# A change to a kernel

A Trainium2 kernel in raw Bass for eight cores. Each change is traced through the code before it is run; then its result is given, and at the end why.

## The inputs

From the reference program:

~~~python
kernel_name = 'mk_seq_preln_d1_jaxref_1024_02a35d'
def setup_inputs(seed: int = 0):
    np.random.seed(seed)
    _w = jnp.asarray
    def _L0_attn_setup():
        import jax, jax.numpy as jnp
        import numpy as np
        import math
        D_KEY = 64
        D_VALUE = 64
        NUM_HEADS = 16
        D_MODEL = D_VALUE * NUM_HEADS
        key = jax.random.key(seed)
        ks = jax.random.split(key, 5)
        B, N = (2, 2048)
        s = 1.0 / math.sqrt(D_MODEL)
        return {'x': jax.random.normal(ks[0], (B, N, D_MODEL), dtype=jnp.float32), 'Wq': jax.random.normal(ks[1], (D_MODEL, D_KEY * NUM_HEADS), dtype=jnp.float32) * s, 'Wk': jax.random.normal(ks[2], (D_MODEL, D_KEY * NUM_HEADS), dtype=jnp.float32) * s, 'Wv': jax.random.normal(ks[3], (D_MODEL, D_MODEL), dtype=jnp.float32) * s, 'Wp': jax.random.normal(ks[4], (D_MODEL, D_MODEL), dtype=jnp.float32) * s}
    _L0_attn_in = _L0_attn_setup()
    def _L0_ffn_setup():
        import jax, jax.numpy as jnp
        import numpy as np
        D_MODEL = 1024
        key = jax.random.key(seed)
        k_x, k_w, k_a1, k_a2 = jax.random.split(key, 4)
        x = jax.random.normal(k_x, (4, 2048, D_MODEL), dtype=jnp.float32)
        weight = jax.random.normal(k_w, (D_MODEL, D_MODEL), dtype=jnp.float32) * 0.02
        aux_weight1 = jax.random.normal(k_a1, (D_MODEL, D_MODEL), dtype=jnp.float32) * 0.02
        aux_weight2 = jax.random.normal(k_a2, (D_MODEL, D_MODEL), dtype=jnp.float32) * 0.02
        bias = jnp.zeros((D_MODEL,), dtype=jnp.float32)
        return {'x': x, 'weight': weight, 'aux_weight1': aux_weight1, 'aux_weight2': aux_weight2, 'bias': bias}
    _L0_ffn_in = _L0_ffn_setup()
    _d = {
        "L0_attn_x": _L0_attn_in["x"],
        "L0_attn_Wq": _L0_attn_in["Wq"],
        "L0_attn_Wk": _L0_attn_in["Wk"],
        "L0_attn_Wv": _L0_attn_in["Wv"],
        "L0_attn_Wp": _L0_attn_in["Wp"],
        "L0_ffn_weight": _L0_ffn_in["weight"],
        "L0_ffn_aux_weight1": _L0_ffn_in["aux_weight1"],
        "L0_ffn_aux_weight2": _L0_ffn_in["aux_weight2"],
        "L0_ffn_bias": _L0_ffn_in["bias"],
    }
    _x0 = _d["L0_attn_x"]
    _d["L0_attn_x"] = jax.random.normal(jax.random.fold_in(jax.random.key(seed), 1), (8, 2048, 1024), dtype=_x0.dtype)
    del _x0
    return _d
~~~

## The kernel

This version passes the check below.

~~~python
import contextlib
from collections import deque
import numpy as np
import ml_dtypes
import concourse.bass as bass
import concourse.mybir as mybir
from concourse.bass_utils import run_bass_kernel_spmd
F32 = mybir.dt.float32
BF16 = mybir.dt.bfloat16
AF = mybir.ActivationFunctionType
ALU = mybir.AluOpType
AX = mybir.AxisListType
N = 2048
D = 1024
NT = N // 128
NK = D // 128
NP = 8
EPS = 1e-5
VW = 96
PW = 66
TA = 4 * PW
GA = TA + 128
QC = 256
NSLOT = 3
BATCH = 2
NPB = 4
NXN = 4
NCQ = N // QC
MPI = 1024 // (2 * QC)
NU = NT // MPI
NQT = QC // 128
NPV = (NQT + 1) // 2
NFILL = 8 - 2 * NSLOT - NPV
class Sem:
    def __init__(self, handle, step):
        self.h = handle
        self.step = step
        self.n = 0
    def inc(self, instr):
        instr.then_inc(self.h, self.step)
        self.n += self.step
        return (self, self.n)
def build_program():
    nc = bass.Bass("TRN2", target_bir_lowering=False)
    x_d = nc.dram_tensor("x", [N, D], F32, kind="ExternalInput").ap()
    wqkv_d = nc.dram_tensor("wqkv", [3, NP, 128, NK * 128], F32, kind="ExternalInput").ap()
    big_d = {}
    for wn in ("w1t", "w2", "w3", "wp"):
        big_d[wn] = nc.dram_tensor(wn, [128, NK * D], F32, kind="ExternalInput").ap()
    bias_d = nc.dram_tensor("bias", [1, D], F32, kind="ExternalInput").ap()
    identb_d = nc.dram_tensor("identb", [128, 128], BF16, kind="ExternalInput").ap()
    identf_d = nc.dram_tensor("identf", [128, 128], F32, kind="ExternalInput").ap()
    out_d = nc.dram_tensor("out", [N, D], F32, kind="ExternalOutput").ap()
    ctx = contextlib.ExitStack()
    E = ctx.enter_context
    with ctx:
        def sb(name, cols, dt):
            return E(nc.sbuf_tensor(name, [128, cols], dt))
        S = sb("S", NK * N, BF16)
        aoT = sb("aoT", NP * N, BF16)
        qT = [sb(f"qT{i}", N, BF16) for i in range(2)]
        kT = [sb(f"kT{i}", N, BF16) for i in range(2)]
        v = [sb(f"v{i}", NT * 2 * VW, BF16) for i in range(2)]
        P = [sb(f"P{i}", 1024, BF16) for i in range(NPB)]
        wsl = [[sb(f"w{n}{i}", NK * 128, BF16) for i in range(2)] for n in "qkv"]
        bufA = sb("bufA", NK * D, BF16)
        bufB = sb("bufB", NK * D, BF16)
        bufC = sb("bufC", NK * D, BF16)
        xs = sb("xs", 6 * D, F32)
        xn = [sb(f"xn{i}", D, BF16) for i in range(NXN)]
        ao = [sb(f"ao{i}", QC, BF16) for i in range(2)]
        sq = [sb(f"sq{i}", N, BF16) for i in range(2)]
        identb = sb("identb_sb", 128, BF16)
        identf = sb("identf_sb", 128, F32)
        onesb = sb("onesb", 1, BF16)
        sixteenth = sb("sixteenth", 128, F32)
        biasb = sb("biasb", D, F32)
        mhalf = sb("mhalf", 1, F32)
        st6 = [sb(f"st6_{i}", 12, F32) for i in range(4)]
        mv = sb("mv", 2 * NT, F32)
        ve = sb("ve", NT, F32)
        rs = sb("rs", NT, F32)
        rs1 = sb("rs1", NT, F32)
        nm = sb("nm", NT, F32)
        ngm = sb("ngm", NT, F32)
        mv2 = sb("mv2", 2 * NT, F32)
        ve2 = sb("ve2", NT, F32)
        rs2 = sb("rs2", NT, F32)
        nm2 = sb("nm2", NT, F32)
        gm = sb("gm", 2, F32)
        g2 = sb("g2", 1, F32)
        cb = [sb(f"cb{i}", 1, F32) for i in range(2)]
        rc = [sb(f"rc{i}", 2 * NQT, F32) for i in range(2)]
        S_k = S[:].rearrange("p (k n) -> p k n", k=NK)
        ao_k = aoT[:].rearrange("p (k n) -> p k n", k=NP)
        A_k = bufA[:].rearrange("p (k n) -> p k n", k=NK)
        B_k = bufB[:].rearrange("p (k n) -> p k n", k=NK)
        A_h = bufA[:].rearrange("p (h k n) -> p h k n", h=2, k=NK)
        B_e = bufB[:].rearrange("p (e k n) -> p e k n", e=NK, k=NK)
        C_k = bufC[:].rearrange("p (k n) -> p k n", k=NK)
        wsl_k = [[w[:].rearrange("p (k n) -> p k n", k=NK) for w in ws] for ws in wsl]
        v_h = [t[:].rearrange("p (g c) -> p g c", c=VW) for t in v]
        aoT_f = aoT[:].bitcast(F32)
        bufC_f = bufC[:].bitcast(F32)
        x_tile = [aoT_f[:, D * t:D * (t + 1)] for t in range(8)]
        x_tile += [xs[:, D * t:D * (t + 1)] for t in range(6)]
        x_tile += [bufC_f[:, D * t:D * (t + 1)] for t in range(2)]
        S_f = S[:].bitcast(F32)
        xn2T = [S[:, 1024 * i:1024 * (i + 1)].rearrange("p (k n) -> p k n", k=NK) for i in range(3)]
        th = [S_f[:, 2048 + 1024 * i:2048 + 1024 * (i + 1)] for i in range(3)]
        sc = [E(nc.psum_tensor(f"sc{i}", [128, 1024], F32)) for i in range(NSLOT)]
        pv = [E(nc.psum_tensor(f"pv{i}", [128, 512], F32)) for i in range(NPV)]
        fl = [E(nc.psum_tensor(f"fl{i}", [128, 512], F32)) for i in range(NFILL)]
        bank = []
        for t in sc:
            bank += [t[:, 0:512], t[:, 512:1024]]
        PV0 = len(bank)
        bank += [t[:] for t in pv]
        FL0 = len(bank)
        bank += [t[:] for t in fl]
        bank_b = [b.bitcast(BF16) for b in bank]
        bank_free = [None] * 8
        TE, VE, SE, SP, GP = nc.tensor, nc.vector, nc.scalar, nc.sync, nc.gpsimd
        def esem(name):
            return Sem(E(nc.semaphore(name)), 1)
        def dsem(name):
            return Sem(E(nc.semaphore(name)), 16)
        s_te, s_ve, s_se, s_gp = esem("s_te"), esem("s_ve"), esem("s_se"), esem("s_gp")
        d_c = dsem("d_c")
        d_b = dsem("d_b")
        d_x = [dsem(f"d_x{t}") for t in range(NT)]
        d_w = [[dsem(f"d_w{n}{i}") for i in range(2)] for n in "qkv"]
        d_A = [dsem(f"d_A{i}") for i in range(4)]
        d_B = [dsem(f"d_B{i}") for i in range(4)]
        d_C = [dsem(f"d_C{i}") for i in range(4)]
        d_o = [dsem(f"d_o{i}") for i in range(3)]
        waited = {}
        def need(eng, *tokens):
            for tok in tokens:
                if tok is None:
                    continue
                sem, n = tok
                if waited.get((eng, sem), 0) < n:
                    eng.wait_ge(sem.h, n)
                    waited[(eng, sem)] = n
        for t in range(NT):
            x_rows = x_d[128 * t:128 * (t + 1), :]
            d_x[t].inc(SP.dma_start(x_tile[t], x_rows))
        x_in = [(d_x[t], 16) for t in range(NT)]
        d_c.inc(SE.dma_start(identb[:], identb_d))
        const_in = d_c.inc(SE.dma_start(identf[:], identf_d))
        def load_slice(n, p):
            return d_w[n][p % 2].inc(GP.dma_start(wsl[n][p % 2][:], wqkv_d[n, p]))
        w_in = {}
        half_in = s_gp.inc(GP.memset(mhalf[:], -0.5))
        need(SE, half_in)
        s_se.inc(SE.activation(nm2[:, 0:1], mhalf[:, 0:1], AF.Identity))
        GP.memset(sixteenth[:], -1.0 / 16.0)
        GP.memset(onesb[:], 1.0)
        for i in range(2):
            gp_ones = s_gp.inc(GP.memset(v[i][:], 1.0))
        def load_quarter(dst, sems, wn, i, after):
            need(GP, *after)
            return sems[i].inc(GP.dma_start(dst[:, 2048 * i:2048 * (i + 1)], big_d[wn][:, 2048 * i:2048 * (i + 1)]))
        quarters = deque()
        ring = {"banks": list(range(8)), "i": 0}
        def next_bank():
            b = ring["banks"][ring["i"] % len(ring["banks"])]
            ring["i"] += 1
            need(TE, bank_free[b])
            return b
        S_in = [[] for _ in range(4)]
        k_in, q_in, v_in = {}, {}, {}
        proj_mm = {}
        sq_in = {}
        g_mm = {}
        def proj_mms(n, p, g, b):
            need(TE, w_in[(n, p)], *S_in[g])
            for k in range(NK):
                ins = TE.matmul(bank[b], wsl_k[n][p % 2][:, k, :], S_k[:, k, 512 * g:512 * (g + 1)],
                                start=(k == 0), stop=(k == NK - 1))
                if k < NK - 1:
                    yield 1
            proj_mm[(n, p)] = s_te.inc(ins)
        def evict_qk(n, p, g, b, eng, sem):
            dst = (qT, kT)[n][p % 2][:, 512 * g:512 * (g + 1)]
            need(eng, proj_mm[(n, p)], qk_done.get(p - 2))
            (q_in, k_in)[n][(p, g)] = bank_free[b] = sem.inc(
                SE.copy(dst, bank[b]) if eng is SE else VE.tensor_copy(dst, bank[b]))
        def square(n, p, g):
            src = (qT, kT)[n][p % 2][:, 512 * g:512 * (g + 1)]
            need(VE, (q_in, k_in)[n][(p, g)], g_mm.get((n, p - 1)))
            sq_in[(n, p, g)] = s_ve.inc(VE.tensor_mul(sq[n][:, 512 * g:512 * (g + 1)], src, src))
        soon = []
        def unit_k(p, g):
            b = next_bank()
            yield from proj_mms(1, p, g, b)
            evict_qk(1, p, g, b, VE, s_ve)
            soon.append(lambda: square(1, p, g))
        def unit_q(p, g):
            b = next_bank()
            yield from proj_mms(0, p, g, b)
            evict_qk(0, p, g, b, VE, s_ve)
            soon.append(lambda: square(0, p, g))
        def v_mms(p, g, b):
            need(TE, w_in[(2, p)], *S_in[g])
            for j in range(4):
                t = 4 * g + j
                for k in range(NK):
                    ins = TE.matmul(bank[b][:, 128 * j:128 * (j + 1)], S_k[:, k, 128 * t:128 * (t + 1)],
                                    wsl_k[2][p % 2][:, k, :], start=(k == 0), stop=(k == NK - 1),
                                    skip_group_check=True)
                    if (j, k) != (3, NK - 1):
                        yield 0.25
            proj_mm[(2, p)] = s_te.inc(ins)
        def evict_v(p, g, b, eng, sem):
            dst = v_h[p % 2][:, 8 * g:8 * (g + 1), 0:64]
            src = bank[b].rearrange("p (g c) -> p g c", c=64)
            need(eng, proj_mm[(2, p)], pv_done.get(p - 2), gp_ones)
            v_in[(p, g)] = bank_free[b] = sem.inc(
                SE.copy(dst, src) if eng is SE else VE.tensor_copy(dst, src))
        def unit_v(p, g):
            b = next_bank()
            yield from v_mms(p, g, b)
            evict_v(p, g, b, VE, s_ve)
        def run(unit):
            for _ in unit:
                pass
        g_in = {}
        cb_in = {}
        def guard1(p, b, own):
            for n in range(2):
                need(TE, gp_ones, bank_free[b], *[sq_in[(n, p, g)] for g in range(4)])
                for t in range(NT):
                    ins = TE.matmul(bank[b][:, GA + NT * n + t:GA + NT * n + t + 1],
                                    sq[n][:, 128 * t:128 * (t + 1)],
                                    onesb[:], start=own, stop=True, skip_group_check=True)
                g_mm[(n, p)] = s_te.inc(ins)
            def evict():
                need(VE, g_mm[(1, p)], g_in.get("gm_read"))
                g_in["gm"] = bank_free[b] = s_ve.inc(VE.tensor_reduce(
                    gm[:], bank[b][:, GA:GA + 2 * NT].rearrange("p (n t) -> p n t", n=2), AX.X, ALU.max))
            return evict
        def guard2(p, b, own):
            need(TE, g_in["gm"], const_in, bank_free[b])
            mm = g_in["gm_read"] = s_te.inc(TE.matmul(bank[b][0:2, TA:TA + 128], gm[:], identf[:],
                                                      start=own, stop=True, skip_group_check=True))
            def evict():
                need(VE, mm, g_in.get("g2_read"))
                m = g_in["g2"] = s_ve.inc(VE.reduce_max(g2[0:2, :], bank[b][0:2, TA:TA + 128], axis=AX.X))
                if not own:
                    need(VE, m)
                    m = s_ve.inc(VE.memset(bank[b][:, TA:TA + 128], 0.0))
                bank_free[b] = m
            return evict
        def guard3(p, b, own):
            need(TE, g_in["g2"], gp_ones, bank_free[b])
            mm = g_in["g2_read"] = s_te.inc(TE.matmul(bank[b][:, GA:GA + 1], sixteenth[0:2, :], g2[0:2, :],
                                                      start=own, stop=True, skip_group_check=True))
            def evict():
                need(VE, mm, exp_done.get(p - 2))
                cb_in[p] = bank_free[b] = s_ve.inc(VE.tensor_copy(cb[p % 2][:], bank[b][:, GA:GA + 1]))
            return evict
        fold = {"w12": [], "w123": {}}
        def unit_w12(e, ch):
            b = next_bank()
            assert A_in[(ch, 3)] and B_in[e | 1]
            for k in range(NK):
                need(TE, A_in[(ch, k // 2)], B_in[e | 1])
                ins = TE.matmul(bank[b], B_e[:, e, k, :], A_h[:, ch, k, :], start=(k == 0), stop=(k == NK - 1))
                if k < NK - 1:
                    yield 1
            fold["w12_mm"] = s_te.inc(ins)
            need(VE, fold["w12_mm"])
            fold["w12_in"] = bank_free[b] = s_ve.inc(
                VE.tensor_copy(C_k[:, e, 512 * ch:512 * (ch + 1)], bank[b]))
            if (e, ch) == (0, 0):
                for i in range(4):
                    quarters.append(lambda t, i=i: load_half_quarter(1, i, [fold["w12_mm"], t]))
            if (e, ch) == (NK - 1, 1):
                fold["w3_in"] = []
                for i in range(4):
                    quarters.append(lambda t, i=i: fold["w3_in"].append(
                        load_quarter(bufA, d_A, "w3", i, [fold["w12_mm"], t])))
        def unit_w123(ct, fh):
            b = next_bank()
            need(TE, fold["w12_in"])
            for k in range(NK):
                need(TE, fold["w3_in"][k // 2])
                ins = TE.matmul(bank[b], C_k[:, k, 128 * ct:128 * (ct + 1)],
                                A_k[:, k, 512 * fh:512 * (fh + 1)], start=(k == 0), stop=(k == NK - 1))
                if k < NK - 1:
                    yield 1
            fold["w123_mm"] = s_te.inc(ins)
            need(VE, fold["w123_mm"], fold["w12_mm"])
            fold["w123_in"] = bank_free[b] = s_ve.inc(
                VE.tensor_copy(B_k[:, ct, 512 * fh:512 * (fh + 1)], bank[b]))
            if (ct, fh) == (NK - 1, 1):
                fold["wp_in"] = []
                for i in range(4):
                    quarters.append(lambda t, i=i: fold["wp_in"].append(
                        load_quarter(bufC, d_C, "wp", i, [fold["w123_mm"], t])))
        qk_mm, exp_in, pv_mm = {}, {}, {}
        qk_done, exp_done, pv_done = {}, {}, {}
        norm_in, ao_mm, aoT_in = {}, {}, {}
        iters = [(p, c, u) for p in range(NP) for c in range(NCQ) for u in range(NU)]
        def emit_qk(t):
            p, c, u = iters[t]
            s = t % NSLOT
            need(TE, bank_free[2 * s], bank_free[2 * s + 1])
            need(TE, q_in[(p, (QC * c) // 512)])
            for i in range(MPI):
                m = MPI * u + i
                need(TE, k_in[(p, m // 4)])
                for h in range(2):
                    ins = TE.matmul(sc[s][:, 512 * h + QC * i:512 * h + QC * (i + 1)],
                                    kT[p % 2][64 * h:64 * (h + 1), 128 * m:128 * (m + 1)],
                                    qT[p % 2][64 * h:64 * (h + 1), QC * c:QC * (c + 1)],
                                    start=True, stop=True, tile_position=(64 * h, 0),
                                    skip_group_check=True)
            qk_mm[t] = s_te.inc(ins)
            qk_done[p] = qk_mm[t]
        def emit_exp(t):
            p, c, u = iters[t]
            s = t % NSLOT
            need(SE, qk_mm[t], cb_in[p], pv_mm.get(t - NPB))
            exp_in[t] = s_se.inc(SE.activation(P[t % NPB][:], sc[s][:], AF.Exp,
                                               bias=cb[p % 2][:], scale=0.125))
            bank_free[2 * s] = bank_free[2 * s + 1] = exp_done[p] = exp_in[t]
        def emit_pv(t):
            p, c, u = iters[t]
            need(TE, exp_in[t], bank_free[PV0])
            for i in range(MPI):
                m = MPI * u + i
                need(TE, v_in[(p, m // 4)])
                for qt in range(NQT):
                    for h in range(2):
                        col = PW * (qt * 2 + h)
                        off = 512 * h + QC * i + 128 * qt
                        ins = TE.matmul(bank[PV0][:, col:col + 65],
                                        P[t % NPB][:, off:off + 128],
                                        v[p % 2][:, VW * (2 * m + h):VW * (2 * m + h) + 65],
                                        start=(u == 0 and i == 0 and qt == 0 and h == 0),
                                        stop=(u == NU - 1 and i == MPI - 1), skip_group_check=True)
            pv_mm[t] = s_te.inc(ins)
            pv_done[p] = pv_mm[t]
        def emit_norm(p, c):
            i = (p * NCQ + c) % 2
            nb = 2 * NQT
            need(VE, pv_done[p], norm_in.get((p * NCQ + c) - 2))
            sums = bank[PV0][:, 0:PW * nb].rearrange("p (g c) -> p g c", c=PW)
            m = s_ve.inc(VE.reciprocal(rc[i][:], sums[:, :, 64]))
            need(VE, m, ao_mm.get((p * NCQ + c) - 2))
            norm_in[p * NCQ + c] = bank_free[PV0] = s_ve.inc(VE.tensor_tensor(
                ao[i][:].rearrange("p (g c) -> p g c", c=64), sums[:, :, 0:64],
                rc[i][:].unsqueeze(2).to_broadcast([128, nb, 64]), ALU.mult))
        def turn_half(p, c, qt):
            i = (p * NCQ + c) % 2
            area = bank[PV0][:, TA:TA + 128]
            need(TE, norm_in[p * NCQ + c], const_in, bank_free[PV0])
            mm = ao_mm[p * NCQ + c] = s_te.inc(TE.matmul(area, ao[i][:, 128 * qt:128 * (qt + 1)], identb[:],
                                                         start=False, stop=True, skip_group_check=True))
            need(VE, mm)
            m = aoT_in[(p, c)] = s_ve.inc(VE.tensor_copy(
                ao_k[:, p, QC * c + 128 * qt:QC * c + 128 * (qt + 1)], area))
            if qt < NQT - 1:
                need(VE, m)
                m = s_ve.inc(VE.memset(area, 0.0))
            bank_free[PV0] = m
        def turn_last(p, c, b):
            i = (p * NCQ + c) % 2
            need(TE, norm_in[p * NCQ + c], const_in)
            for qt in range(NQT):
                ins = TE.transpose(bank_b[b][:, 128 * qt:128 * (qt + 1)],
                                   ao[i][:, 128 * qt:128 * (qt + 1)], identb[:])
            mm = ao_mm[p * NCQ + c] = s_te.inc(ins)
            need(VE, mm)
            aoT_in[(p, c)] = bank_free[b] = s_ve.inc(
                VE.tensor_copy(ao_k[:, p, QC * c:QC * (c + 1)], bank_b[b][:, 0:QC]))
        xr = {}
        x1_in, add_done, x2_in, xn2_in, t2_mm, xn2T_in, ff_mm, tanh_in, th_in, out_in = ({} for _ in range(10))
        xn_read = {}
        wp_add = {}
        stage = {"tail": False}
        late = []
        norm_later = []
        def scalar_soon(thunk):
            if stage["tail"]:
                thunk()
            else:
                late.append(thunk)
        def reload(t):
            need(SP, add_done.get(t - 6), xn_in[8 + t % 6])
            xr[t] = d_x[t].inc(SP.dma_start(xs[:, D * (t % 6):D * (t % 6 + 1)], x_d[128 * t:128 * (t + 1), :]))
        def x1_tile(t):
            return xs[:, D * (t % 6):D * (t % 6 + 1)]
        def emit_base(t):
            need(GP, xr[t], rs1_in)
            x1_in[t] = s_gp.inc(GP.tensor_scalar(x1_tile(t), x1_tile(t), rs1[:, t:t + 1], nm[:, t:t + 1],
                                                 ALU.mult, ALU.add))
        early = {}
        def wp_mms(t, fh, b, ks):
            for k in ks:
                ins = TE.matmul(bank[b], ao_k[:, k, 128 * t:128 * (t + 1)],
                                C_k[:, k, 512 * fh:512 * (fh + 1)], start=(k == ks[0]), stop=(k == ks[-1]))
                if k != ks[-1]:
                    yield 1
            mm = s_te.inc(ins)
            need(VE, mm, x1_in[t], early.get((t, fh)))
            xh = x1_tile(t)[:, 512 * fh:512 * (fh + 1)]
            wp_add[(t, fh)] = bank_free[b] = s_ve.inc(VE.tensor_add(xh, xh, bank[b]))
        def unit_wp_early(t, fh):
            b = next_bank()
            need(TE, *fold["wp_in"], aoT_in[(NP - 2, (128 * t) // QC)])
            yield from wp_mms(t, fh, b, range(NP - 1))
            early[(t, fh)] = wp_add[(t, fh)]
        def unit_wp(t, fh):
            b = next_bank()
            need(TE, *fold["wp_in"], aoT_in[(NP - 1, (128 * t) // QC)])
            yield from wp_mms(t, fh, b, range(NP - 1, NP) if (t, fh) in early else range(NP))
            if stage["tail"]:
                x1_stats(t, fh)
            else:
                soon.append(lambda: x1_stats(t, fh))
        def x1_stats(t, fh):
            need(VE, wp_add[(t, fh)])
            st = st6[t % 4]
            m = s_ve.inc(VE.bn_stats(st[:, 6 * fh:6 * (fh + 1)], x1_tile(t)[:, 512 * fh:512 * (fh + 1)]))
            if fh == 1:
                need(VE, m)
                m = s_ve.inc(VE.bn_aggr(mv2[:, 2 * t:2 * t + 2], st[:]))
                need(VE, m)
                m = s_ve.inc(VE.tensor_scalar(ve2[:, t:t + 1], mv2[:, 2 * t + 1:2 * t + 2], EPS, None, ALU.add))
                need(GP, m, gp_ones)
                m = s_gp.inc(GP.tensor_tensor(rs2[:, t:t + 1], ve2[:, t:t + 1], mhalf[:, 0:1], ALU.pow))
                need(GP, m)
                m = s_gp.inc(GP.tensor_scalar(nm2[:, t:t + 1], mv2[:, 2 * t:2 * t + 1], rs2[:, t:t + 1],
                                              -1.0, ALU.mult, ALU.mult))
                def normalise():
                    if stage["tail"]:
                        need(SE, m, xn_read.get(t - NXN), wp_add[(t, 1)])
                        xn2_in[t] = s_se.inc(SE.activation(xn[t % NXN][:], x1_tile(t), AF.Identity,
                                                           bias=nm2[:, t:t + 1], scale=rs2[:, t:t + 1]))
                    else:
                        need(GP, m, xn_read.get(t - NXN), wp_add[(t, 1)])
                        xn2_in[t] = s_gp.inc(GP.tensor_scalar(xn[t % NXN][:], x1_tile(t), rs2[:, t:t + 1],
                                                              nm2[:, t:t + 1], ALU.mult, ALU.add))
                if stage["tail"]:
                    norm_later.append(normalise)
                else:
                    normalise()
        def unit_t2(t):
            b = next_bank()
            need(TE, xn2_in[t])
            for k in range(NK):
                ins = TE.transpose(bank_b[b][:, 128 * k:128 * (k + 1)], xn[t % NXN][:, 128 * k:128 * (k + 1)],
                                   identb[:])
                if k < NK - 1:
                    yield 0.25
            xn_read[t] = s_te.inc(ins)
            eng, sem = (SE, s_se) if stage["tail"] else (VE, s_ve)
            need(eng, xn_read[t], ff_mm.get(t - 3), proj_mm[(0, NP - 1)], proj_mm[(1, NP - 1)],
                 proj_mm[(2, NP - 1)])
            dst, src = S[:, 1024 * (t % 3):1024 * (t % 3 + 1)], bank_b[b][:, 0:1024]
            xn2T_in[t] = bank_free[b] = sem.inc(SE.copy(dst, src) if stage["tail"] else VE.tensor_copy(dst, src))
        def last_tile():
            t = NT - 1
            sums = []
            def add_and_store(h, c0, w, m):
                need(VE, m)
                m = s_ve.inc(VE.tensor_add(h, h, x1_tile(t)[:, c0:c0 + w]))
                need(SP, m)
                d_o[t % 3].inc(SP.dma_start(out_d[128 * t:128 * (t + 1), c0:c0 + w], h))
            for c0, w in ((0, 512), (512, 256), (768, 256)):
                b = next_bank()
                need(TE, fold["w123_in"], xn2T_in[t])
                for k in range(NK):
                    ins = TE.matmul(bank[b][:, 0:w], xn2T[t % 3][:, k, :], B_k[:, k, c0:c0 + w],
                                    start=(k == 0), stop=(k == NK - 1))
                ff_mm[t] = s_te.inc(ins)
                need(VE, ff_mm[t], out_in.get(t - 3), bias_in)
                h = th[t % 3][:, c0:c0 + w]
                m = bank_free[b] = s_ve.inc(VE.tensor_add(h, bank[b][:, 0:w], biasb[:, c0:c0 + w]))
                need(SE, m)
                m = s_se.inc(SE.activation(h, h, AF.Tanh))
                sums.append((h, c0, w, m))
                if c0 == 768:
                    for args in sums:
                        add_and_store(*args)
            return
            yield
        def unit_ff(t, fh):
            b = next_bank()
            need(TE, fold["w123_in"], xn2T_in[t])
            for k in range(NK):
                ins = TE.matmul(bank[b], xn2T[t % 3][:, k, :], B_k[:, k, 512 * fh:512 * (fh + 1)],
                                start=(k == 0), stop=(k == NK - 1))
                if k < NK - 1:
                    yield 1
            ff_mm[t] = s_te.inc(ins)
            need(VE, ff_mm[t], out_in.get(t - 3), bias_in)
            h = th[t % 3][:, 512 * fh:512 * (fh + 1)]
            m0 = bank_free[b] = s_ve.inc(VE.tensor_add(h, bank[b], biasb[:, 512 * fh:512 * (fh + 1)]))
            def rest():
                need(SE, m0)
                m = s_se.inc(SE.activation(h, h, AF.Tanh))
                need(GP, m, wp_add[(t, fh)])
                add_done[t] = s_gp.inc(GP.tensor_add(h, h, x1_tile(t)[:, 512 * fh:512 * (fh + 1)]))
                if fh == 1:
                    need(SP, add_done[t])
                    out_in[t] = d_o[t % 3].inc(SP.dma_start(out_d[128 * t:128 * (t + 1), :], th[t % 3]))
                    if t + 6 < NT:
                        reload(t + 6)
            scalar_soon(rest)
        t1_mm = {}
        xn_in = {}
        xn1 = [xn[i] if i < NXN else P[i - NXN] for i in range(2 * NXN)]
        def ln1_tile(t):
            need(VE, x_in[t])
            st = st6[t % 4]
            for h in range(2):
                m = s_ve.inc(VE.bn_stats(st[:, 6 * h:6 * (h + 1)], x_tile[t][:, 512 * h:512 * (h + 1)]))
            need(VE, m)
            m = s_ve.inc(VE.bn_aggr(mv[:, 2 * t:2 * t + 2], st[:]))
            need(VE, m)
            s_ve.inc(VE.tensor_scalar(ngm[:, t:t + 1], mv[:, 2 * t:2 * t + 1], -1.0, None, ALU.mult))
            m = s_ve.inc(VE.tensor_scalar(ve[:, t:t + 1], mv[:, 2 * t + 1:2 * t + 2], EPS, None, ALU.add))
            need(GP, m, gp_ones)
            m = s_gp.inc(GP.tensor_tensor(rs[:, t:t + 1], ve[:, t:t + 1], mhalf[:, 0:1], ALU.pow))
            if t % 4 == 0:
                need(GP, m)
                nm_in[t] = s_gp.inc(GP.tensor_tensor(nm[:, t:t + 1], ngm[:, t:t + 1], rs[:, t:t + 1], ALU.mult))
                return
            eng, sem = (VE, s_ve) if t == NT - 1 else (GP, s_gp)
            need(eng, m, t1_mm.get(t - 2 * NXN))
            xn_in[t] = sem.inc(eng.tensor_scalar(xn1[t % (2 * NXN)][:], x_tile[t], ngm[:, t:t + 1],
                                                 rs[:, t:t + 1], ALU.add, ALU.mult))
        nm_in = {}
        def ln1_se(t):
            need(SE, nm_in[t], t1_mm.get(t - 2 * NXN))
            xn_in[t] = s_se.inc(SE.activation(xn1[t % (2 * NXN)][:], x_tile[t], AF.Identity,
                                              bias=nm[:, t:t + 1], scale=rs[:, t:t + 1]))
        def ln1_turn(t, eng, sem):
            b = next_bank()
            need(TE, xn_in[t], const_in)
            for k in range(NK):
                ins = TE.transpose(bank_b[b][:, 128 * k:128 * (k + 1)],
                                   xn1[t % (2 * NXN)][:, 128 * k:128 * (k + 1)], identb[:])
            t1_mm[t] = s_te.inc(ins)
            need(eng, t1_mm[t])
            dst = S_k[:, :, 128 * t:128 * (t + 1)]
            src = bank_b[b][:, 0:1024].rearrange("p (k n) -> p k n", k=NK)
            bank_free[b] = sem.inc(SE.copy(dst, src) if eng is SE else VE.tensor_copy(dst, src))
            S_in[t // 4].append(bank_free[b])
        def first_proj(n, p, g):
            b = next_bank()
            run(v_mms(p, g, b) if n == 2 else proj_mms(n, p, g, b))
            return b
        need(TE, const_in)
        for _ in range(20):
            TE.matmul(bank[7][:, 0:128], identb[:], identb[:], start=True, stop=True)
        need(GP, x_in[0])
        w_in[(1, 0)] = load_slice(1, 0)
        for t in range(4):
            ln1_tile(t)
            if t == 0:
                ln1_se(0)
            if t == 1:
                w_in[(0, 0)] = load_slice(0, 0)
            ln1_turn(t, SE, s_se)
            for _ in range((8, 12, 14, 8)[t]):
                TE.matmul(bank[7][:, 0:128], identb[:], identb[:], start=True, stop=True)
        w_in[(2, 0)] = load_slice(2, 0)
        for g in range(NT // 4 - 1):
            t0 = 4 * g + 4
            ln1_tile(t0)
            ln1_tile(t0 + 1)
            ln1_se(t0)
            bk = first_proj(1, 0, g)
            bq = first_proj(0, 0, g)
            evict_qk(1, 0, g, bk, SE, s_se)
            ln1_turn(t0, SE, s_se)
            evict_qk(0, 0, g, bq, SE, s_se)
            ln1_turn(t0 + 1, SE, s_se)
            ln1_tile(t0 + 2)
            ln1_tile(t0 + 3)
            if g == 0:
                w_in[(1, 1)] = load_slice(1, 1)
                ln1_turn(6, SE, s_se)
                ln1_turn(7, SE, s_se)
                evict_v(0, 0, first_proj(2, 0, 0), SE, s_se)
            elif g == 1:
                bv = first_proj(2, 0, 1)
                ln1_turn(10, SE, s_se)
                evict_v(0, 1, bv, SE, s_se)
                ln1_turn(11, SE, s_se)
                evict_qk(1, 1, 0, first_proj(1, 1, 0), SE, s_se)
            else:
                for h in range(3):
                    square(1, 0, h)
                    square(0, 0, h)
                ln1_turn(14, SE, s_se)
                bv = first_proj(2, 0, 2)
                ln1_turn(15, VE, s_ve)
                evict_v(0, 2, bv, SE, s_se)
                evict_qk(1, 1, 1, first_proj(1, 1, 1), SE, s_se)
        b = first_proj(1, 0, 3)
        evict_qk(1, 0, 3, b, VE, s_ve)
        square(1, 0, 3)
        b = first_proj(0, 0, 3)
        evict_qk(0, 0, 3, b, SE, s_se)
        square(0, 0, 3)
        evict_qk(1, 1, 2, first_proj(1, 1, 2), SE, s_se)
        ring["banks"] = [7, 4, 5, 6]
        ring["i"] = 0
        b = next_bank()
        values = v_mms(0, 3, b)
        for _ in range(8):
            next(values)
        guard1(0, next_bank(), True)()
        for t in range(BATCH):
            emit_qk(t)
        guard2(0, next_bank(), True)()
        for _ in range(8):
            next(values)
        guard3(0, next_bank(), True)()
        run(values)
        evict_v(0, 3, b, VE, s_ve)
        for g in range(3):
            square(1, 1, g)
        need(GP, x_in[NT - 1])
        for n in (0, 2):
            w_in[(n, 1)] = load_slice(n, 1)
        A_in, B_in = {}, {}
        def load_half_quarter(ch, i, after):
            need(GP, *after)
            c0 = 4096 * ch + 1024 * i
            A_in[(ch, i)] = d_A[i].inc(GP.dma_start(bufA[:, c0:c0 + 1024], big_d["w1t"][:, c0:c0 + 1024]))
        def load_columns(e, after):
            need(GP, *after)
            B_in[e] = d_B[e // 2].inc(GP.dma_start(bufB[:, 1024 * e:1024 * (e + 1)],
                                                   big_d["w2"][:, 1024 * e:1024 * (e + 1)]))
        for i in range(4):
            quarters.append(lambda t, i=i: load_half_quarter(0, i, [t]))
        for e in range(NK):
            quarters.append(lambda t, e=e: load_columns(e, [t]))
        need(VE, xn_in[NT - 4], xn_in[NT - 2])
        s_ve.inc(VE.tensor_mul(nm[:], ngm[:], rs[:]))
        rs1_in = s_ve.inc(VE.tensor_scalar(rs1[:], rs[:], 1.0, None, ALU.add))
        ring["banks"] = [FL0]
        units = deque()
        cur = []
        def advance(cost):
            while not cur and units:
                unit = units.popleft()
                c = next(unit, None)
                if c is not None:
                    cur.append(unit)
                    cost -= c
            while cur and cost > 0:
                c = next(cur[0], None)
                if c is None:
                    cur.pop()
                else:
                    cost -= c
        def finish():
            if cur:
                run(cur.pop())
        folds = deque()
        for j in range(16):
            folds.append(lambda j=j: unit_w12(j % NK, j // NK))
        for j in range(16):
            folds.append(lambda j=j: unit_w123(j // 2, j % 2))
        N_FOLD = [8, 4, 4, 4, 4, 4, 4]
        def queue_pair(p):
            if p > 0:
                units.append(unit_v(p, 3))
            if p + 1 == NP:
                for t, fh in ((4, 1), (5, 0), (5, 1)):
                    units.append(unit_wp_early(t, fh))
                return
            mine = [folds.popleft() for _ in range(N_FOLD[p])]
            keys = [lambda g=g: unit_k(p + 1, g) for g in range(3 if p == 0 else 0, 4)]
            queries = [lambda g=g: unit_q(p + 1, g) for g in range(4)]
            values = [lambda g=g: unit_v(p + 1, g) for g in range(3)]
            for make in mine + keys + queries + values if p == NP - 2 else keys + queries + values + mine:
                units.append(make())
        LAG = 3
        def end_step(t):
            while norm_later:
                norm_later.pop(0)()
            if 6 <= t + 2 < NT:
                scalar_soon(lambda: emit_base(t + 2))
            return
            yield
        def push_tail(t):
            units.append(unit_wp(t, 0))
            if t >= LAG:
                units.append(unit_ff(t - LAG, 0))
            units.append(unit_wp(t, 1))
            if t >= LAG:
                units.append(unit_ff(t - LAG, 1))
            if t >= 1:
                units.append(unit_t2(t - 1))
            units.append(end_step(t))
        def push_chunk(c):
            for t in range((QC * c) // 128, (QC * (c + 1)) // 128):
                push_tail(t)
        guards = {(5, 0): guard1, (6, 0): guard2, (7, 0): guard3}
        late_guards = {(6, 2): guard1, (7, 0): guard2, (7, 2): guard3}
        n_iter = len(iters)
        PERP = NCQ * NU
        for t0 in range(0, n_iter, BATCH):
            p, c, u = iters[t0]
            step = u // BATCH
            if t0 % PERP == 0:
                queue_pair(p)
                if p == NP - 2:
                    need(SP, pv_mm[t0 - 1])
                    for t in range(6):
                        reload(t)
                        emit_base(t)
            if (p, c, step) == (1, 3, 0):
                bias_in = d_b.inc(GP.dma_start(biasb[:], bias_d.partition_broadcast(128)))
            if (step == 0 and c in ((5, 6, 7) if p == 0 else (1, 2, 3))) and p + 2 < NP:
                n = (1, 0, 2)[(c - 1) % 4]
                need(GP, proj_mm[(n, p)], pv_mm.get(t0 - 1))
                w_in[(n, p + 2)] = load_slice(n, p + 2)
            if quarters and (step == 1 or (p == 0 and step == 3)):
                quarters.popleft()(pv_mm.get(t0 - 1))
            for t in range(t0, t0 + BATCH):
                emit_exp(t)
            while late:
                late.pop(0)()
            for t in range(t0 + BATCH, min(t0 + 2 * BATCH, n_iter)):
                emit_qk(t)
            if cur and step % 2:
                finish()
            else:
                advance(4)
            for t in range(t0, t0 + BATCH):
                emit_pv(t)
            prev = (p, c - 1) if c else (p - 1, NCQ - 1)
            guard = (late_guards if p == NP - 2 else guards).get((c, step))
            evict = guard(p + 1, PV0, False) if guard and p + 1 < NP else None
            if step in (1, 2) and prev[0] >= 0:
                turn_half(*prev, step - 1)
                if step == 2 and p == NP - 1 and c:
                    push_chunk(c - 1)
            if evict:
                evict()
            if step == NU // BATCH - 1:
                emit_norm(p, c)
            while soon:
                soon.pop(0)()
        finish()
        while soon:
            soon.pop(0)()
        while late:
            late.pop(0)()
        stage["tail"] = True
        ring["banks"] = list(range(8))
        ring["i"] = 0
        for _ in range(2):
            run(units.popleft())
        turn_last(NP - 1, NCQ - 1, next_bank())
        push_chunk(NCQ - 1)
        for t, fh in ((NT - 3, 0), (NT - 3, 1), (NT - 2, 0)):
            units.append(unit_ff(t, fh))
        units.append(unit_t2(NT - 1))
        units.append(unit_ff(NT - 2, 1))
        units.append(last_tile())
        while units:
            run(units.popleft())
        for s in d_o:
            SP.wait_ge(s.h, s.n)
        nc.all_engine_barrier()
    return nc
_NC_CACHE = {}
def _get_nc():
    if "nc" not in _NC_CACHE:
        _NC_CACHE["nc"] = build_program()
    return _NC_CACHE["nc"]
def _rows(w):
    w = np.asarray(w, dtype=np.float32)
    return np.ascontiguousarray(w.reshape(NK, 128, -1).transpose(1, 0, 2).reshape(128, -1))
def _columns(w, parts):
    w = np.asarray(w, dtype=np.float32)
    return np.ascontiguousarray(w.reshape(NK, 128, parts, -1).transpose(1, 2, 0, 3).reshape(128, -1))
def _slices(w):
    w = np.asarray(w, dtype=np.float32)
    return w.reshape(NK, 128, NP, 128).transpose(2, 1, 0, 3).reshape(NP, 128, NK * 128)
def kernel(L0_attn_x, L0_attn_Wq, L0_attn_Wk, L0_attn_Wv, L0_attn_Wp,
           L0_ffn_weight, L0_ffn_aux_weight1, L0_ffn_aux_weight2, L0_ffn_bias):
    x = np.ascontiguousarray(np.asarray(L0_attn_x, dtype=np.float32))
    shared = {
        "wqkv": np.ascontiguousarray(np.stack([_slices(L0_attn_Wq), _slices(L0_attn_Wk), _slices(L0_attn_Wv)])),
        "wp": _rows(L0_attn_Wp),
        "w1t": _columns(np.asarray(L0_ffn_weight, dtype=np.float32).T, 2),
        "w2": _columns(L0_ffn_aux_weight1, NK),
        "w3": _rows(L0_ffn_aux_weight2),
        "bias": np.ascontiguousarray(np.asarray(L0_ffn_bias, dtype=np.float32).reshape(1, D)),
        "identb": np.eye(128, dtype=ml_dtypes.bfloat16),
        "identf": np.eye(128, dtype=np.float32),
    }
    nc = _get_nc()
    in_maps = [{"x": np.ascontiguousarray(x[b]), **shared} for b in range(8)]
    res = run_bass_kernel_spmd(nc, in_maps, core_ids=list(range(8)))
    return np.stack([r["out"] for r in res.results], axis=0)
~~~

## The check

Each version is built for the chip and then run in the instruction-level simulator with its race detector on. The run must end, and the outputs must be finite and agree with the reference within bounds. A version can fail by a data race, a semaphore race, a deadlock, NaN or inf, wrong values, a read of memory that it has not written, or a refusal by the build. The simulator fills memory that was never written with NaN and refuses most reads of bytes that still belong to an earlier tile.

## Change 1, to the kernel above

~~~diff
--- before.py
+++ after.py
@@ -398,6 +398,7 @@
             need(GP, xr[t], rs1_in)
             x1_in[t] = s_gp.inc(GP.tensor_scalar(x1_tile(t), x1_tile(t), rs1[:, t:t + 1], nm[:, t:t + 1],
                                                  ALU.mult, ALU.add))
+        xn2T_half = {}
         early = {}
         def wp_mms(t, fh, b, ks):
             for k in ks:
@@ -462,19 +463,28 @@
             need(eng, xn_read[t], ff_mm.get(t - 3), proj_mm[(0, NP - 1)], proj_mm[(1, NP - 1)],
                  proj_mm[(2, NP - 1)])
             dst, src = S[:, 1024 * (t % 3):1024 * (t % 3 + 1)], bank_b[b][:, 0:1024]
+            if t == NT - 1:
+                need(VE, xn_read[t], ff_mm.get(t - 3), proj_mm[(0, NP - 1)], proj_mm[(1, NP - 1)],
+                     proj_mm[(2, NP - 1)])
+                xn2T_in[t] = s_ve.inc(VE.tensor_copy(dst[:, 0:512], src[:, 0:512]))
+                xn2T_half[t] = bank_free[b] = s_se.inc(SE.copy(dst[:, 512:1024], src[:, 512:1024]))
+                return
             xn2T_in[t] = bank_free[b] = sem.inc(SE.copy(dst, src) if stage["tail"] else VE.tensor_copy(dst, src))
         def last_tile():
             t = NT - 1
             sums = []
             def add_and_store(h, c0, w, m):
-                need(VE, m)
-                m = s_ve.inc(VE.tensor_add(h, h, x1_tile(t)[:, c0:c0 + w]))
+                eng, sem = (GP, s_gp) if w == 512 else (VE, s_ve)
+                need(eng, m)
+                m = sem.inc(eng.tensor_add(h, h, x1_tile(t)[:, c0:c0 + w]))
                 need(SP, m)
                 d_o[t % 3].inc(SP.dma_start(out_d[128 * t:128 * (t + 1), c0:c0 + w], h))
             for c0, w in ((0, 512), (512, 256), (768, 256)):
                 b = next_bank()
                 need(TE, fold["w123_in"], xn2T_in[t])
                 for k in range(NK):
+                    if k == NK // 2:
+                        need(TE, xn2T_half[t])
                     ins = TE.matmul(bank[b][:, 0:w], xn2T[t % 3][:, k, :], B_k[:, k, c0:c0 + w],
                                     start=(k == 0), stop=(k == NK - 1))
                 ff_mm[t] = s_te.inc(ins)
~~~

### Trace

1. Hunks in order.
 - Hunk 1 adds an empty dict `xn2T_half`.
 - Hunk 2, in `unit_t2` for t = 15, repeats the wait list for VE. VE copies `src[:, 0:512]` of `bank_b[b]` to `dst[:, 0:512]` in S, and SE copies `[:, 512:1024]`. `xn2T_in[15]` is the VE token, while `xn2T_half[15]` and `bank_free[b]` are the SE token. Then it returns.
 - Hunk 3, in `add_and_store`, moves the 512-wide add to GP with `s_gp`. The 256-wide adds stay on VE.
 - Hunk 4, in `last_tile`, adds `need(TE, xn2T_half[t])` at k = 4.

2. Who calls `unit_t2(15)`, and in which order? After `push_chunk(7)` the tail holds wp(14,0), ff(11,0), wp(14,1), ff(11,1), t2(13), end_step(14), wp(15,0), ff(12,0), wp(15,1), ff(12,1), t2(14), end_step(15). Then come ff(13,0), ff(13,1), ff(14,0), t2(15), ff(14,1) and last_tile. `stage["tail"]` is True, so `eng, sem = (SE, s_se)` and the old `need(eng, ...)` still covers SE. `xn2_in[15]` exists, since `end_step(15)` ran `norm_later`. The generator's `return` after its yields is harmless to `run`.

3. Do the destination writes wait for the old readers? Slot 15 % 3 = 0 is S columns 0..1023, last read by tile 12's ff matmuls. `ff_mm[12]` is the token of ff(12,1), already emitted. SE waits for it through the first need and VE through the added one. Both also wait for the three last projections. The two writes are disjoint: 0..511 and 512..1023. On the destination side no pair is unordered.

4. Does each matmul read finished bytes? `xn2T[0]` splits 1024 columns as k by 128, so k = 0..3 is columns 0..511 (VE) and k = 4..7 is 512..1023 (SE). First chunk (0,512): TE waits for `xn2T_in[15]`, runs k = 0..3, waits for `xn2T_half[15]` at k = 4 and finishes at k = 7. For the chunks at 512 and 768 both waits have already been met. The k == 4 line closes this for the SE half. A wait inside an accumulation group changes no `start` flag, and SE's copy depends on nothing that TE issues later, so no cycle appears.

5. `bank_free[b]` records only the SE token. Could bank b be rewritten while VE still reads it? The allocations after t2(15) are one for ff(14,1) and three for last_tile. The ring has eight banks, so b does not come round again. The incomplete token has no consumer.

6. The source side needs its own look. `bank_b[b]` is a bf16 view of one 512-column fp32 bank, 2048 bytes per partition. VE reads bytes 0..1023 and SE reads bytes 1024..2047 of the same bank, on all 128 partitions, so all four quadrants are shared. What orders the two reads? VE waits for `xn_read[15]` on `s_te` plus older tokens; SE waits for the same tokens. Neither waits for the other: there is no `need(SE, xn2T_in[t])` and no `need(VE, xn2T_half[t])`. Both are released by the last transpose.

7. Can time keep them apart? Just before, VE has the bias add of ff(14,0) and SE has its `rest` tanh, which waits for that add. TE meanwhile runs eight transposes. Nothing long and certain separates VE's 512-element read from SE's, and nothing in semaphores does. The Trainium skill's PSUM page states that two engines on one bank and quadrant at once raise `PSUM_COLLISION`, that ScalarE-read with VectorE-read is included, that disjoint columns do not help, and that colliding readers mostly get wrong data. This is an unordered bank conflict by that rule.

8. Does the old code ever place two engines on one bank this way? The removed case used one engine per bank: `xn2T_in[t] = bank_free[b] = sem.inc(...)`. Other evictions likewise name one engine, and `turn_half` has TE wait for `bank_free[PV0]`, set by VE. So the passing result does not show that the checker tolerates simultaneous readers. Whether it flags read against read cannot be seen in the printed lines; a detector of byte overlaps alone would see two disjoint reads.

9. GP add: are the operands ready? For c0 = 0, `need(GP, m)` waits for the SE tanh of h. That tanh waited for the VE bias add, an `s_ve` value above that of `wp_add[(15, 0)]`, which wrote `x1_tile(15)` columns 0..511. Waiting for the later `s_ve` count therefore covers the x1 write too. h lies in `th[0]`, fp32 in S; x1 lies in xs. Both are SBUF, so GP's ban on PSUM is not touched.

10. Does `th[0]` still belong to tile 12's store? VE waits for `out_in[12]` before its bias add, and GP comes after that through tanh. Columns 0..511 (GP) are disjoint from 512..767 and 768..1023 (VE). The store waits for `m`, now an `s_gp` token, through `need(SP, m)`.

11. SP order: the first store waits for GP, the next two for VE. All three increment `d_o[0]`, and the only later wait is the final `SP.wait_ge(s.h, s.n)` for the full total. VE's wait for `out_in[12]` precedes all three stores causally, so they cannot meet it early. GP's earlier work is tile 14's adds, whose inputs do not depend on last_tile. No semaphore race or hang follows.

12. Values: the same transposed data is copied, with the same bf16 rounding and the same fp32 add. With correct reads the result is unchanged.

13. Weighing: data order into S, the k = 4 wait, bank reuse and the GP add all hold. What remains is the pair of reads by VE and SE of one PSUM bank, released by the same token with no order between them. If the checker applies the bank rule to reads, the first failure is a reported bank conflict at `unit_t2(15)`. If it watches only writes, the version would run cleanly. The forecast leans to the conflict, with real doubt left by step 8.

Verdict before the run: it fails with a data race (chance of passing: 42 in 100).

### Result

The version failed with a data race.

~~~text
PsumBankConflict: PSUM bank conflict (core 0): Activation READ(fl0) and the earlier DVE READ(fl0) both use PSUM bank 7, partitions 0-31, and nothing orders them: the earlier instruction is DVE instruction #744 and engine Activation is only synchronized with DVE instructions through #743.
Prior Instruction I-13210 : DVE TensorCopy out=[dt.bfloat16@S_set:[[16384, 128], [1, 512]]] in=[dt.bfloat16@fl0_set:[[1024, 128], [1, 512]]]  update:S[s_ve]++1
Current Instruction I-13211 : ACT TensorCopy out=[dt.bfloat16@S_set+512:[[16384, 128], [1, 512]]] in=[dt.bfloat16@fl0_set+512:[[1024, 128], [1, 512]]]  update:S[s_se]++1
~~~

## Trying a fix

Step 6 found this. Prior I-13210 is the VE copy, DVE #744; current I-13211 is the SE copy, which knows DVE only through #743. Both read fl0, bank 7. A repair must make SE wait for `xn2T_in[t]`; TE still starts on the first half early.

~~~diff
--- before.py
+++ after.py
@@ -468,4 +468,5 @@
                      proj_mm[(2, NP - 1)])
                 xn2T_in[t] = s_ve.inc(VE.tensor_copy(dst[:, 0:512], src[:, 0:512]))
+                need(SE, xn2T_in[t])
                 xn2T_half[t] = bank_free[b] = s_se.inc(SE.copy(dst[:, 512:1024], src[:, 512:1024]))
                 return
~~~

The token `xn2T_in[15]` is the `s_ve` count of the VE copy itself, so SE reads bank 7 only after VE has finished. `bank_free[b]` then covers both reads. VE's copy waits for nothing later on SE, so no cycle forms. TE still runs k = 0..3 after the first half. The hidden risk is the GP add, whose operands and store are ordered by tanh and `need(SP, m)`; it looks sound. Chance of passing: 93 in 100.

The patched version passed the check.

The run confirms that ordering SE after the VE copy removes the conflict, though the patched version was not run on a chip. The patch cures the fault and gives up the overlap of the two copies; TE may still start after the first half. "A repair must make SE wait" is too strong: transposing the halves into two banks would also separate the reads. The hunk with the GP add passed only together with the others.

## Why change 1 failed

The deciding rule is in the Trainium skill's PSUM page and in the message: accesses by two engines to one bank and quadrant must be ordered, even when both are reads of disjoint columns. Before the change, one engine copied the whole bank, so no second reader existed. A chip would be exposed too, since nothing certain keeps the two reads apart, though the actual timing was not run.

The trace in hindsight. Step 6 decided it, and step 7 rightly found nothing in time that separates the reads for certain. Step 8 left open whether the checker flags read against read; the message settles that it does, even for disjoint columns. The chance of 42 rested on that doubt. The `GP` add and the wait at `k == NK // 2`, examined in steps 4 and 9 to 11, remain in the patched version.

To carry over. When one PSUM evacuation is split between ScalarE and VectorE, check that the halves lie in different banks or quadrants, or that a semaphore orders the two engines; disjoint columns and read-only access are not enough.
